# A change to a kernel

A Trainium2 kernel in raw Bass. Each change is traced through the code before it is run; then its result is given, and at the end why.

## The inputs

From the reference program:

~~~python
kernel_name = 'mk_hybrid_d1_jaxref_r4_891d67'
~~~

The reference program's inputs, by name, type and shape:

~~~text
L0_attn_a_x: float32 [8, 512, 256]
L0_attn_a_w_qkv: float32 [256, 3072]
L0_attn_a_w_out: float32 [1024, 256]
L0_attn_a_b_out: float32 [256]
L0_attn_b_w_aq: float32 [256, 8, 128]
L0_attn_b_w_ak: float32 [256, 8, 128]
L0_attn_b_w_av: float32 [256, 8, 128]
L0_attn_b_w_ao: float32 [8, 128, 256]
L0_ffn_norm_w: float32 [256]
L0_ffn_gate_w: float32 [8, 256]
L0_ffn_gate_b: float32 [8]
L0_ffn_mlp1_w: float32 [8, 512, 256]
L0_ffn_mlp1_b: float32 [8, 512]
L0_ffn_mlp2_w: float32 [8, 256, 256]
L0_ffn_mlp2_b: float32 [8, 256]
~~~

## The kernel

This version passes the check below. Parts that the changes do not touch are left out, as marked.

~~~python
from contextlib import ExitStack
import numpy as np
import concourse.bass as bass
from concourse import mybir
F32 = mybir.dt.float32
F32R = mybir.dt.float32r
I32 = mybir.dt.int32
U32 = mybir.dt.uint32
ALU = mybir.AluOpType
ACT = mybir.ActivationFunctionType
AX = mybir.AxisListType.X
NB, N, D = 8, 512, 256
TT = N // 128
NT = NB * TT
NU = NB * 8
E, HID = 8, 256
NS = 2 * NT + E - 1
# ... lines 18 to 21 left out
PARTS = ((0,), (1, 3), (2,))
LIMIT, ALPHA = 7.0, 1.702
EPS = float(np.finfo(np.float32).eps)
K1, L1 = 6, 40
L2 = NS - L1
# ... lines 27 to 37 left out
def program(nc, T):
# ... lines 39 to 43 left out
    with ctx:
        def sb(name, shape, dt=F32, c=ctx):
            return c.enter_context(nc.sbuf_tensor(name, shape, dt))
        bank = [ctx.enter_context(nc.psum_tensor(f"bank{i}", [128, 512], F32)) for i in range(8)]
# ... lines 48 to 52 left out
        w1hD, w1lD = dram("w1hD", [128, E, 1024]), dram("w1lD", [128, E, 1024])
# ... lines 54 to 60 left out
        ident = cst[:, C_ID:C_ID + 128]
# ... lines 62 to 72 left out
        w2 = sb("w2", [128, NT])
# ... lines 74 to 88 left out
        on = sb("on", [128, NSP], F32R)
# ... lines 90 to 109 left out
        d_w1s, p_w1, d_w1o, d_w, d_w2 = (sem(n) for n in ("d_w1s", "p_w1", "d_w1o", "d_w", "d_w2"))
# ... lines 111 to 117 left out
        class Phase:
            def __init__(self, s, nx):
                self.m_x, self.m_qk, self.m_v, self.m_s = (sem(n + s) for n in ("m_x", "m_qk", "m_v", "m_s"))
                self.m_t, self.m_o, self.m_y = (sem(n + s) for n in ("m_t", "m_o", "m_y"))
# ... lines 122 to 141 left out
        def top_two(e, q, piece, bt, lg, v8, i8, if8, dv):
# ... lines 143 to 167 left out
            else:
# ... lines 169 to 173 left out
                e.tensor_tensor(w2[:, g0:g0 + TT], w1[:, g0:g0 + TT], dv[:], ALU.mult).then_inc(q.v_w, 1)
# ... lines 175 to 227 left out
        def gather(e, ph, q, a):
            if a == 0:
                e.wait_ge(r_ls, 4 * ph + 2)
                e.wait_ge(q.d_h, 16 * K1)
                e.wait_ge(q.p_xs, NB - 2)
            if a == L1:
                e.wait_ge(r_ls, 4 * ph + 4)
                e.wait_ge(q.d_h, 16 * NB)
            if a > 3:
                e.wait_ge(f_x, NS * ph + a - 3)
            rows = hD[ph][0:K1 * N] if a < L1 else hD[ph]
            e.indirect_dma_start(Gs[ph][:, a % 4], None, rows, bass.IndirectOffsetOnAxis(
                ap=idx[:, a:a + 1], axis=0)).then_inc(d_g[a % 4], 16)
# ... lines 241 to 345 left out
        def attention_a():
            c = ExitStack()
            def b(name, shape, dt=F32):
                return sb(f"{name}_0", shape, dt, c)
# ... lines 350 to 353 left out
            with c:
# ... lines 355 to 357 left out
                W1h = W1A[:].rearrange("p x k n -> p x (k n)")
# ... lines 359 to 393 left out
                def tensor(e):
                    def turn4(src, kc, out, o=bank[7]):
                        for t in range(TT):
                            i = e.transpose(o[:, t * 128:(t + 1) * 128], src[:, t, kc * 128:(kc + 1) * 128], ident)
# ... lines 398 to 403 left out
                    def proj_qk(u, j):
# ... lines 405 to 421 left out
                        i.then_inc(q.m_qk, 1)
                    def proj_v(g, t):
                        bt, half = divmod(g, 2)
                        c0 = 2048 + half * 512
                        if bt == 0 and t == 0:
                            e.wait_ge(a_whi, SPLIT_AT[4 + half])
                            e.wait_ge(v_wlo, SPLIT_AT[4 + half])
                        if half == 0 and t == 0:
# ... lines 430 to 445 left out
                        o, ts = bank[v_bank(g, t)][:], slice(t * 128, (t + 1) * 128)
# ... lines 447 to 451 left out
                        i.then_inc(q.m_v, 1)
                    def scores(h, t):
# ... lines 454 to 456 left out
                        ts = slice(t * 128, w)
# ... lines 458 to 474 left out
                    def turn_p(h, part):
# ... lines 476 to 482 left out
                        for cc in PARTS[part]:
                            for t in range(cc, TT):
                                i = e.transpose(o[:, at:at + 128],
                                                P[:, h % 3, OFF[t] + cc * 128:OFF[t] + cc * 128 + 128], ident)
                                at += 128
                        i.then_inc(q.m_t, 1)
                    def attend(u):
# ... lines 490 to 503 left out
                        i.then_inc(q.m_o, 1)
                    def outproj(bt, half):
                        if half:
# ... lines 507 to 517 left out
                        if bt == 0 and half == 0:
                            e.wait_ge(d_wo, 16)
                        for t2 in range(2):
                            t = half * 2 + t2
# ... lines 522 to 558 left out
                    for u in range(NU):
                        bt, p = divmod(u, 8)
                        nx = bt + 1 < NB
                        for hl in range(2):
                            h = 2 * u + hl
                            if h + 2 < 2 * NU:
# ... lines 565 to 574 left out
                            if u + 2 + hl < NU:
# ... lines 576 to 605 left out
                def scalar(e):
                    def split(n):
                        cn, kc = SPLIT[n]
                        cs = slice(cn * 512, (cn + 1) * 512)
# ... lines 610 to 613 left out
                        e.copy(Wh[:, kc, cs], OT[:, n % 8]).then_inc(a_whi, 1)
                    def x_high(bt, kc):
                        e.wait_ge(q.m_x, turned(bt, kc))
                        if bt > 1 and kc == 0:
                            e.wait_ge(q.m_qk, 16 * bt - 16)
                            e.wait_ge(q.m_v, 8 * bt - 8)
                        e.copy(xTh[:, bt % 2, kc], x_bank(bt, kc)[:]).then_inc(q.a_xT, 1)
                    def high(u, j):
                        e.wait_ge(q.m_qk, 2 * u + j + 1)
# ... lines 623 to 626 left out
                        for hl in range(2):
                            own = slice(64 * hl, 64 * hl + 64)
                            e.copy((QS, KS)[j][own, u % 2, hl], bank[j][own, :]).then_inc(q.a_q, 1)
                    def exps(h):
# ... lines 631 to 634 left out
                        for t in range(TT):
                            ps = P[:, pb, OFF[t]:OFF[t] + (t + 1) * 128]
                            i = e.activation(ps, ps, ACT.Exp, bias=mn[:, pb, t:t + 1], scale=-1.0,
                                             accum_out=rs[:, pb, t:t + 1])
                        i.then_inc(q.a_exp, 1)
                    def copy_p(h, part):
                        n = flip(h, part)
                        cs = PARTS[part]
                        w = sum((TT - cc) * 128 for cc in cs)
                        e.wait_ge(q.m_t, n + 1)
                        if h > 1 and part == 0:
                            e.wait_ge(q.m_o, h // 2)
                        e.copy(PT[:, h % 2, PTO[cs[0]]:PTO[cs[0]] + w], bank[4 + n % 2][:, 0:w]).then_inc(q.a_pt, 1)
                    def heads(u):
                        e.wait_ge(q.m_o, u + 1)
# ... lines 650 to 667 left out
                    x_high(0, 0)
                    x_high(0, 1)
# ... lines 670 to 680 left out
                    for u in range(NU):
                        bt, p = divmod(u, 8)
                        nx = bt + 1 < NB
                        for hl in range(2):
# ... lines 685 to 692 left out
                            if h + 2 < 2 * NU:
                                exps(h + 2)
                            if u + 2 + hl < NU:
                                high(u + 2 + hl, 1 - hl)
                            if p in (1, 2) and hl == 0 and nx:
                                x_high(bt + 1, p - 1)
# ... lines 699 to 702 left out
                def vector(e):
                    def split(n):
                        cn, kc = SPLIT[n]
                        cs = slice(cn * 512, (cn + 1) * 512)
                        e.wait_ge(a_whi, n + 1)
                        e.tensor_tensor(Wl[:, kc, cs], OT[:, n % 8], Wh[:, kc, cs].bitcast(F32),
# ... lines 709 to 731 left out
                    def gate_in(bt, half):
                        if half == 0:
# ... lines 734 to 739 left out
                        for t in (2 * half, 2 * half + 1):
                            i = e.tensor_scalar(hh[:, t, 1:D], X[:, bt % 3, t, 1:D], mvs[:, 1, t, 0:1], r2[:, t:t + 1],
                                                ALU.subtract, ALU.mult)
                        if half:
                            i.then_inc(q.h_in, 1)
                    def x_low(bt, kc):
                        e.wait_ge(q.a_xT, turned(bt, kc))
                        e.tensor_tensor(xTl[:, bt % 2, kc], x_bank(bt, kc)[:], xTh[:, bt % 2, kc].bitcast(F32),
                                        ALU.subtract).then_inc(q.v_xT, 1)
                    def low(u, j):
                        k = u % 2
                        for hl in range(2):
                            own, other = (slice(64 * i, 64 * i + 64) for i in (hl, 1 - hl))
# ... lines 753 to 756 left out
                    def copy_k(u):
                        if u > 1:
                            e.wait_ge(q.m_s, 6 * u - 6)
                        for hl in range(2):
                            own, other = (slice(64 * i, 64 * i + 64) for i in (hl, 1 - hl))
                            e.wait_ge(q.a_q, 4 * u + 3 + hl)
                            e.tensor_copy(KS[other, u % 2, hl], KS[own, u % 2, hl].bitcast(F32)).then_inc(v_kd, 1)
                    def v_copy(g, t):
                        e.wait_ge(q.m_v, 4 * g + t + 1)
                        if g > 1 and t == 0:
                            e.wait_ge(q.m_o, 4 * g - 4)
                        e.tensor_copy(V[:, g % 2, t], bank[v_bank(g, t)][:]).then_inc(v_v, 1)
                    def maxima(h, t):
# ... lines 770 to 775 left out
                        e.tensor_tensor_reduce(out=P[:, pb, OFF[t]:OFF[t] + w], in0=score(h, t),
                                               in1=tab[:, 512 - w:512], scale=-SLOPES[h % 16], scalar=3e38, op0=ALU.add,
# ... lines 778 to 783 left out
                    def residual(bt, half):
                        k = bt % 3
                        e.wait_ge(q.m_y, 2 * bt + half + 1)
                        e.wait_ge(p_xb, 4 * bt + 4)
                        xh = X[:, k, 2 * half:2 * half + 2]
# ... lines 789 to 866 left out
                    x_low(0, 0)
                    x_low(0, 1)
# ... lines 869 to 892 left out
                    for u in range(NU):
                        bt, p = divmod(u, 8)
                        nx = bt + 1 < NB
                        for hl in range(2):
                            h = 2 * u + hl
                            n = h + 2
                            if n < 2 * NU:
# ... lines 900 to 906 left out
                            if p in (1, 2) and hl and nx:
                                x_low(bt + 1, p - 1)
                            if u + 2 < NU:
# ... lines 910 to 925 left out
                def gpsimd(e):
# ... lines 927 to 939 left out
                    def split_w1(i):
                        k = W1_ORDER[i]
                        raw, H = stage[:].rearrange("p a b -> p (a b)"), W1h[:, k % W1_STAY]
# ... lines 943 to 946 left out
                    def scale(h):
# ... lines 948 to 980 left out
                    scale(0)
                    for u in range(NU):
                        bt, p = divmod(u, 8)
                        scale(2 * u + 1)
                        if u == NU - 1:
                            for a in range(4):
                                gather(e, 0, q, a)
                        else:
                            scale(2 * u + 2)
# ... lines 990 to 1009 left out
                def sync(e):
# ... lines 1011 to 1015 left out
                    def fetch_x(n):
                        e.dma_start(X[:, n % 3], T["x"][n].rearrange("(t p) d -> p t d", p=128)).then_inc(q.d_x[n % 3], 16)
                    fetch_x(0)
                    e.dma_start(cst[:], T["c_cst"]).then_inc(d_cst, 16)
                    e.dma_start(bout[:], T["b_out"].partition_broadcast(128)).then_inc(d_cst, 16)
                    for n in range(12):
                        cn, kc = SPLIT[n]
                        if n == 8:
                            e.dma_start(tab[:], T["tab"][0]).then_inc(d_tab, 16)
                            e.dma_start(nw[:], T["norm_w"]).then_inc(d_gw, 16)
                            e.dma_start(gw[:], T["gate_wT"]).then_inc(d_gw, 16)
                            e.dma_start(gb[:], T["gate_b"].partition_broadcast(128)).then_inc(d_gw, 16)
                            e.dma_start(nw0[:], T["norm_w"][0, 0:1].partition_broadcast(128)).then_inc(d_gw, 16)
                            e.dma_start(gw0[:], T["gate_wT"][0, 0].partition_broadcast(128)).then_inc(d_gw, 16)
                            e.dma_start(WO[:], T["wo"][0]).then_inc(d_wo, 16)
                        if n >= 8:
                            e.wait_ge(v_wlo, n - 7)
                        e.dma_start(OT[:, n % 8], T["qkv"][0][:, kc, cn * 512:(cn + 1) * 512]).then_inc(d_st[n % 8], 16)
                    fetch_x(1)
                    fetch_x(2)
                    e.dma_start(stage[:, 0, 0:48], T["mlp_b"]).then_inc(d_b0, 16)
                    e.wait_ge(p_qs, 4)
                    e.dma_start(first_rows, T["w1"][0, :, 0:512]).then_inc(d_b0, 16)
# ... lines 1039 to 1048 left out
                    for bt in range(NB):
# ... lines 1050 to 1056 left out
                        if bt == 0:
                            e.wait_ge(d_b1, 48)
                            for i, k in enumerate(W1_ORDER):
                                if i:
                                    e.wait_ge(d_w1o, 32 * i)
                                e.dma_start(stage[:].rearrange("p a b -> p (a b)"), T["w1"][:, k]).then_inc(d_w1s, 16)
                                e.dma_start(share[:, 0:512], w0D[k].partition_broadcast(128)).then_inc(d_w1s, 16)
                                e.wait_ge(p_w1, 2 * i + 1)
                                e.dma_start(w1hD[:, k], W1h[:, k % W1_STAY].bitcast(F32)).then_inc(d_w1o, 16)
                                e.wait_ge(p_w1, 2 * i + 2)
                                e.dma_start(w1lD[:, k], stage[:].rearrange("p a b -> p (a b)")).then_inc(d_w1o, 16)
# ... lines 1068 to 1070 left out
                            e.dma_start(w1hD[0:1, :, 0:512], first[0]).then_inc(d_w1o, 16)
                            e.dma_start(w1lD[0:1, :, 0:512], first[1]).then_inc(d_w1o, 16)
                    e.wait_ge(d_w1o, 32 * E + 48)
                    e.wait_ge(q.m_qk, 2 * NU)
                    e.wait_ge(q.m_v, 64)
                    return store, None
            return (tensor, scalar, vector, gpsimd, sync), q
        def attention_b(experts_finals, q_a):
            c = ExitStack()
            def b(name, shape, dt=F32):
                return sb(f"{name}_1", shape, dt, c)
            q = Phase("b", 3)
# ... lines 1083 to 1089 stand in the diff
                xn = b("xn", [128, TT, D])
                P = b("P", [128, 2, WIDE])
                xTh = b("xTh", [128, 2, 512], F32R)
                xTl = b("xTl", [128, 2, 512], F32R)
                rp = b("rp", [128, 2, 2, 512])
                rf = b("rf", [128, 2, 512])
                yg = b("yg", [128, 4, 2, D])
                V = b("V", [128, 2, TT, 512])
                PT = b("PT", [128, 2, WIDE])
                xl = b("xl", [128, TT, D])
                mn, rs, rc = (b(n, [128, 2, 4]) for n in ("mn", "rs", "rc"))
                reach(R2 + 48 * 1024, "gap_1", c)
# ... lines 1102 to 1123 left out
                def tensor(e):
                    def turn4(src, kc, out, o=bank[7]):
                        for t in range(TT):
                            i = e.transpose(o[:, t * 128:(t + 1) * 128], src[:, t, kc * 128:(kc + 1) * 128], ident)
# ... lines 1128 to 1138 left out
                    def proj_qk(u, j):
# ... lines 1140 to 1156 left out
                        i.then_inc(q.m_qk, 1)
                    def proj_v(g, t):
                        bt, half = divmod(g, 2)
                        c0 = 2048 + half * 512
                        if bt == 0 and t == 0:
                            e.wait_ge(a_whi, 12 + SPLIT_AT[4 + half])
                            e.wait_ge(v_wlo, 12 + SPLIT_AT[4 + half])
                        if half == 0 and t == 0:
# ... lines 1165 to 1169 left out
                        o, ts = v_bank(g, t)[:], slice(t * 128, (t + 1) * 128)
# ... lines 1171 to 1175 left out
                        i.then_inc(q.m_v, 1)
                    def proj_v_first(g):
                        for kc, t in ((0, 0), (0, 1), (1, 0), (1, 1), (0, 2), (1, 2), (0, 3), (1, 3)):
# ... lines 1179 to 1185 left out
                            o, ts = v_bank(g, t)[:], slice(t * 128, (t + 1) * 128)
# ... lines 1187 to 1189 left out
                            if kc:
                                i.then_inc(q.m_v, 1)
# ... lines 1192 to 1199 left out
                    def scores(u, t):
                        k = u % 2
                        w = (t + 1) * 128
                        ts = slice(t * 128, w)
                        o = score(u, t)
                        if t == 3:
                            e.wait_ge(q.a_q, 2 * u + 2)
                            e.wait_ge(p_lo, 2 * u + 2)
# ... lines 1208 to 1220 left out
                    def turn_p(u, part):
# ... lines 1222 to 1230 left out
                        for cc in PARTS[part]:
                            for t in range(cc, TT):
                                i = e.transpose(o[:, at:at + 128],
                                                P[:, u % 2, OFF[t] + cc * 128:OFF[t] + cc * 128 + 128], ident)
                                at += 128
                        i.then_inc(q.m_t, 1)
                    def attend(u):
# ... lines 1238 to 1248 left out
                        i.then_inc(q.m_o, 1)
                    def outproj(bt, half):
                        if half:
# ... lines 1252 to 1260 left out
                        if bt == 0 and half == 0:
                            e.wait_ge(d_wo, 32)
                        for t2 in range(2):
                            t = half * 2 + t2
# ... lines 1265 to 1283 left out
                    keep_warm(e, ident, 30)
                    for t in range(TT):
                        e.wait_ge(q.v_xn, t + 1)
                        for kc in range(2):
                            i = e.transpose(bank[7 - 7 * kc][:, t * 128:(t + 1) * 128], xn[:, t, kc * 128:(kc + 1) * 128], ident)
# ... lines 1289 to 1301 left out
                    for u in range(NU):
                        bt, p = divmod(u, 8)
                        nx = bt + 1 < NB
                        if u + 1 < NU:
# ... lines 1306 to 1330 left out
                        if u + 3 < NU:
# ... lines 1332 to 1350 left out
                def scalar(e):
                    def x_high(bt, kc):
                        e.wait_ge(q.m_x, turned(bt, kc))
                        if bt:
                            e.wait_ge(q.m_qk, 16 * bt)
                            e.wait_ge(q.m_v, 8 * bt)
                        e.copy(xTh[:, kc], bank[7 - 7 * kc][:]).then_inc(q.a_xT, 1)
# ... lines 1358 to 1363 left out
                    def v_copy(g, t):
                        e.wait_ge(q.m_v, 4 * g + t + 1)
                        if g > 1 and t == 0:
                            e.wait_ge(q.m_o, 4 * g - 4)
                        e.copy(V[:, g % 2, t], v_bank(g, t)[:]).then_inc(a_v, 1)
                    def exps(u, half):
                        pb = u % 2
                        if half == 0:
# ... lines 1372 to 1374 left out
                        for t in (2 * half, 2 * half + 1):
                            ps = P[:, pb, OFF[t]:OFF[t] + (t + 1) * 128]
                            i = e.activation(ps, ps, ACT.Exp, bias=mn[:, pb, t:t + 1], scale=-1.0,
                                             accum_out=rs[:, pb, t:t + 1])
                        if half:
                            i.then_inc(q.a_exp, 1)
                    def scale(u):
                        e.wait_ge(q.v_rc, u + 1)
                        for t in range(TT):
                            ps = P[:, u % 2, OFF[t]:OFF[t] + (t + 1) * 128]
                            i = e.activation(ps, ps, ACT.Copy, scale=rc[:, u % 2, t:t + 1])
                        i.then_inc(q.n_p, 1)
                    def copy_p(u, part):
                        n = 3 * u + part
                        cs = PARTS[part]
                        w = sum((TT - cc) * 128 for cc in cs)
                        e.wait_ge(q.m_t, n + 1)
                        if u > 1 and part == 0:
                            e.wait_ge(q.m_o, u - 1)
                        e.copy(PT[:, u % 2, PTO[cs[0]]:PTO[cs[0]] + w], bank[4 + n % 2][:, 0:w]).then_inc(q.a_pt, 1)
                    def heads(u):
                        e.wait_ge(q.m_o, u + 1)
# ... lines 1397 to 1399 left out
                    def gate_in(bt):
# ... lines 1401 to 1407 left out
                        for t in range(TT):
                            i = e.activation(hh[:, t, 1:D], xl[:, t, 1:D], ACT.Copy, scale=r2[:, t:t + 1])
# ... lines 1410 to 1415 left out
                    def weigh(bt):
                        e.wait_ge(d_yg, 32 * bt)
                        for t in range(TT):
                            for j in range(2):
                                g = bt * TT + t
                                i = e.activation(yg[:, t, j], yg[:, t, j], ACT.Copy, scale=(w1, w2)[j][:, g:g + 1])
# ... lines 1422 to 1426 left out
                    x_high(0, 0)
                    x_high(0, 1)
# ... lines 1429 to 1436 left out
                    scale(0)
                    for u in range(NU):
# ... lines 1439 to 1441 left out
                        if p == 5 and nx:
                            x_high(bt + 1, 1)
# ... lines 1444 to 1447 left out
                        if u + 2 < NU:
# ... lines 1449 to 1451 left out
                        v = u + 3 < NU and (u + 3) % 4 == 0
                        if v:
                            v_copy((u + 3) // 4, 0)
                        if u + 1 < NU:
# ... lines 1456 to 1458 left out
                        if u + 1 < NU:
# ... lines 1460 to 1463 left out
                        if u + 1 < NU:
                            scale(u + 1)
# ... lines 1466 to 1474 left out
                        if p == 4 and nx:
                            x_high(bt + 1, 0)
                    return gate_in, gate_high, ratio
                def vector(e):
                    def combine(bt, n):
# ... lines 1480 to 1489 left out
                        e.scalar_tensor_tensor(x, yg[:, t, j], (w1, w2)[j][:, g:g + 1], x, ALU.mult,
                                               ALU.add).then_inc(v_cb, 1)
                    def stats(w, bt, t):
                        if bt == 0 and w == 0:
                            e.wait_ge(v_cb, 2 * t + 2)
                        elif t == 0 and w == 0:
                            if bt < 2:
                                e.wait_ge(v_cb, 8 * bt + 8)
                            else:
                                e.wait_ge(p_cb, 8 * bt - 8)
# ... lines 1500 to 1524 left out
                    def x_low(bt, kc):
                        e.wait_ge(q.a_xT, turned(bt, kc))
                        e.tensor_tensor(xTl[:, kc], bank[7 - 7 * kc][:], xTh[:, kc].bitcast(F32),
                                        ALU.subtract).then_inc(q.v_xT, 1)
                    def rope(u, j):
                        o, r = bank[j], rp[:, j]
                        e.wait_ge(q.m_qk, 2 * u + j + 1)
# ... lines 1532 to 1538 left out
                    def maxima(u, t):
# ... lines 1540 to 1543 left out
                        e.tensor_tensor_reduce(out=P[:, pb, OFF[t]:OFF[t] + w], in0=score(u, t),
                                               in1=tab[:, 0, 512 - w:512], scale=-1.0 / 128, scalar=3e38, op0=ALU.add,
# ... lines 1546 to 1551 left out
                    def residual(bt, half):
                        e.wait_ge(q.m_y, 2 * bt + half + 1)
                        xh = X[:, bt % 3, 2 * half:2 * half + 2]
# ... lines 1555 to 1616 left out
                    x_low(0, 0)
                    x_low(0, 1)
# ... lines 1619 to 1626 left out
                    for u in range(NU):
                        bt, p = divmod(u, 8)
                        nx = bt + 1 < NB
                        if u + 1 < NU:
                            for t in (3, 2, 1, 0):
                                maxima(u + 1, t)
                                if p == 5 and nx and t in (2, 0):
                                    x_low(bt + 1, 1 - t // 2)
# ... lines 1635 to 1639 left out
                        if u + 1 < NU and (v or u + 3 >= NU):
                            invert(u + 1)
                        if u + 3 < NU:
# ... lines 1643 to 1651 left out
                def gpsimd(e):
# ... lines 1653 to 1676 left out
                    def combine(bt):
                        e.wait_ge(q.d_x[bt % 3], 16 * (bt // 3) + 16)
                        e.wait_ge(a_yw, bt - 1)
                        for j in range(2):
                            for t in range(TT):
                                x = X[:, bt % 3, t]
                                if j:
                                    e.wait_ge(p_cb, 8 * (bt - 2) + t + 1)
                                e.tensor_tensor(x, x, yg[:, t, j], ALU.add).then_inc(p_cb, 1)
                    def rope(u, j):
                        e.wait_ge(v_rp, 2 * u + j + 1)
                        if u:
                            e.wait_ge(q.a_q, 2 * (u - 1) + j + 1)
                            e.wait_ge(p_lo, 2 * (u - 1) + j + 1)
                        e.tensor_tensor(rf[:, j], rp[:, j, 0], rp[:, j, 1], ALU.add).then_inc(p_rf, 1)
                    def low(u):
                        for j, (H, L) in enumerate(((Qh, Ql), (Kh, Kl))):
# ... lines 1694 to 1696 left out
                            e.tensor_tensor(L[:, u % 2], rf[:, j], H[:, u % 2].bitcast(F32), ALU.subtract).then_inc(p_lo, 1)
# ... lines 1698 to 1708 left out
                    for u in range(NU):
                        bt, p = divmod(u, 8)
                        if u + 2 < NU:
# ... lines 1712 to 1719 left out
                        if u + 3 < NU:
# ... lines 1721 to 1724 left out
                        if u == NU - 1:
                            for a in range(4):
                                gather(e, 1, q, a)
# ... lines 1728 to 1736 left out
                def fetch(e, bt):
# ... lines 1738 to 1744 left out
                    else:
                        e.wait_ge(p_cb, 8 * bt - 16)
# ... lines 1747 to 1752 left out
                def sync(e):
# ... lines 1754 to 1769 left out
                    e.dma_start(tab[:], T["tab"][1]).then_inc(d_tab, 16)
# ... lines 1771 to 1785 left out
        d_br = sem("d_br")
        d_y = [sem(f"d_y{i}") for i in range(4)]
        a_fx, v_fx, f_up, v_gl, a_sg, v_ac = (
            sem(n) for n in ("a_fx", "v_fx", "f_up", "v_gl", "a_sg", "v_ac"))
        f_a, a_at, f_dn, a_y = (sem(n) for n in ("f_a", "a_at", "f_dn", "a_y"))
        d_end, a_fin, v_fin, d_xr = (sem(n) for n in ("d_end", "a_fin", "v_fin", "d_xr"))
        def experts(ph, q):
            c = ExitStack()
            last = ph == 1
            T0 = ph * NS
            BL = NB - 1
            def b(name, shape, dt=F32):
                return sb(f"{name}f_{ph}", shape, dt, c)
            with c:
                def weights():
                    return b("W1l", [128, E, 2, 512], F32R), b("W2", [128, E, 2, D])
                if not last:
                    W1l, W2 = weights()
                    W1h = W1A
# ... lines 1805 to 1811 stand in the diff
                if last:
                    reach(PB + 36 * 1024, "gap_2", c)
                    W1h = b("W1h", [128, E, 2, 512], F32R)
                    reach(PB + 72 * 1024, "gap_3", c)
                    xr = b("xr", [128, NB, TT, D])
                    reach(R2, "gap_4", c)
                    W1l, W2 = weights()
                    rooms = []
                    for w, n in ((W1h, 4), (W1l, 4)):
                        wide = w[:].bitcast(F32).rearrange("p x k n -> p (x k n)")
                        rooms += [wide[:, i * 2048:(i + 1) * 2048] for i in range(n)]
                    rooms = [m.rearrange("p (j t d) -> p j t d", j=2, t=TT) for m in rooms]
                else:
                    assert nc.sbuf_base <= R2
                    Wh, Wl = WhB, WlB
# ... lines 1827 to 1832 stand in the diff
                    e.wait_ge(q.m_x, 2 * NB)
                def tensor(e, late):
                    outproj, gate_turn, gate_logits = late
                    def flip_x(a):
                        o = bank[2]
                        e.wait_ge(d_g[a % 4], 16 * (ph * ((NS + 3 - a % 4) // 4) + a // 4 + 1))
                        if a == 0:
                            e.wait_ge(q.v_mx, (8, 4)[ph] * NU)
                        else:
                            e.wait_ge(v_fx, T0 + a)
                        for kc in range(2):
# ... lines 1844 to 1860 stand in the diff
                            wh = W1h[:, ex, kc].rearrange("p x n -> p (x n)")
                            wl = W1l[:, ex, kc].rearrange("p x n -> p (x n)")
                            e.matmul(o[:], XTh[:, k, kc], wh, start=kc == 0, stop=False)
                            e.matmul(o[:], XTh[:, k, kc], wl, start=False, stop=False)
# ... lines 1865 to 1882 stand in the diff
                        r = e.value_load(etab[0:1, a:a + 1], min_val=0, max_val=E - 1)
                        ex = bass.ds(r, 1)
                        e.matmul(o, on[:, a:a + 1].broadcast_to([128, 128]), BR[:], start=True, stop=False)
                        for kc in range(2):
                            i = e.matmul(o, AT[:, k, kc], W2[:, ex, kc].rearrange("p x n -> p (x n)"), start=False,
                                         stop=kc == 1)
                        i.then_inc(f_dn, 1)
                    flip_x(0)
# ... lines 1891 to 1904 stand in the diff
                        if a == 0:
                            outproj(BL, 1)
                        elif a == 7:
                            gate_turn(BL, 0)
                        elif a == 8:
                            gate_turn(BL, 1)
                        elif a == 9:
                            gate_logits(BL)
                        elif a == 14:
                            e.wait_ge(q.v_lg, NB)
                            rank(e, ph, BL)
                        elif a == 17:
                            e.wait_ge(r_op, 2 * (NB * ph + NB) - 1)
                            tally(e, ph, 1)
                        elif a == 31:
                            pick(e, ph, 1)
                def scalar(e, late):
                    gate_in, gate_high, ratio = late
                    def x_high(a):
                        k = a % 2
                        src = bank[2][:, 0:256].rearrange("p (a b) -> p a b", a=2)
                        e.wait_ge(f_x, T0 + a + 1)
                        if a > 1:
                            e.wait_ge(f_up, T0 + a - 1)
# ... lines 1929 to 1937 stand in the diff
                        e.wait_ge(f_a, T0 + a + 1)
                        if a > 1:
                            e.wait_ge(f_dn, T0 + a - 1)
                        e.copy(AT[:, k], src).then_inc(a_at, 1)
                    def y_copy(a):
                        e.wait_ge(f_dn, T0 + a + 1)
                        if a > 3:
                            e.wait_ge(d_y[a % 4], 16 * (ph * ((NS + 3 - a % 4) // 4) + a // 4))
                        e.copy(Y[:, a % 4], bank[4 + a % 2][:, 0:D]).then_inc(a_y, 1)
                    def split(n):
                        cn, kc = SPLIT[n]
                        cs = slice(cn * 512, (cn + 1) * 512)
                        if n == 0:
                            e.wait_ge(q.m_o, NU)
                            e.wait_ge(q.m_y, 2 * NB)
                        e.wait_ge(d_st[n % 2], 16 * (n // 2) + 48)
                        e.copy(Wh[:, kc, cs], stage[:, n % 2]).then_inc(a_whi, 1)
                    scores_over(e)
                    x_high(0)
                    x_high(1)
# ... lines 1958 to 1973 stand in the diff
                        elif a == 7:
                            gate_high(BL, 0)
                        elif a == 8:
                            gate_high(BL, 1)
                        elif a == 12:
                            ratio(BL)
                    if last:
                        for bt in range(NB):
                            for t in range(TT):
                                g = bt * TT + t
                                if t == 0:
                                    e.wait_ge(d_st[bt], STAGED[bt] + 32)
                                y1 = rooms[bt][:, 1, t]
                                e.activation(y1, y1, ACT.Copy, scale=w2[:, g:g + 1]).then_inc(a_fin, 1)
                def vector(e, late):
                    residual, stats, gather_stats, normal, gate_in, top = late
                    def x_low(a):
                        k = a % 2
                        src = bank[2][:, 0:256].rearrange("p (a b) -> p a b", a=2)
# ... lines 1993 to 1999 stand in the diff
                        e.tensor_scalar(li[:, k], o[:, HID:2 * HID], LIMIT, -LIMIT, ALU.min, ALU.max).then_inc(v_gl, 1)
                        e.wait_ge(v_gl, g0 + 2)
# ... lines 2002 to 2009 stand in the diff
                        cs = slice(cn * 512, (cn + 1) * 512)
                        e.wait_ge(a_whi, 12 + n + 1)
                        e.tensor_tensor(Wl[:, kc, cs], stage[:, n % 2], Wh[:, kc, cs].bitcast(F32),
                                        ALU.subtract).then_inc(v_wlo, 1)
                    def behind(a):
                        if a == 0:
                            residual(BL, 1)
                        elif a == 1:
                            for t in range(TT):
                                stats(1, BL, t)
                            gather_stats(1, BL)
# ... lines 2021 to 2036 left out
                            route(e, q, ph, BL, 3)
                            route(e, q, ph, BL, 4)
                        elif 18 <= a < 18 + LIST_PIECES[1] // 2:
                            listing(e, ph, 1, 2 * (a - 18))
                            listing(e, ph, 1, 2 * (a - 18) + 1)
                        elif a in (32, 33):
                            for piece in range(3):
                                places(e, ph, 1, 3 * (a - 32) + piece)
                    scores_over(e)
                    e.memset(BR[:].bitcast(F32), 0.0).then_inc(v_set, 1)
                    x_low(0)
# ... lines 2048 to 2062 stand in the diff
                            y0, y1 = rooms[bt][:, 0], rooms[bt][:, 1]
                            e.wait_ge(d_xr, 16 * NB)
                            e.wait_ge(d_st[bt], STAGED[bt] + 32)
                            for t in range(TT):
                                g = bt * TT + t
                                e.scalar_tensor_tensor(xr[:, bt, t], y0[:, t], w1[:, g:g + 1], xr[:, bt, t], ALU.mult,
                                                       ALU.add).then_inc(v_fin, 1)
                            e.wait_ge(v_fin, 5 * bt + 4)
                            e.wait_ge(a_fin, TT * bt + TT)
                            e.tensor_tensor(xr[:, bt], xr[:, bt], y1, ALU.add).then_inc(v_fin, 1)
                def gpsimd(e, late):
                    deviation, mean_square, residual = late
                    def scatter(a):
                        e.wait_ge(a_y, T0 + a + 1)
                        e.indirect_dma_start(yD[ph], bass.IndirectOffsetOnAxis(ap=place[:, a:a + 1], axis=0), Y[:, a % 4],
                                             None).then_inc(d_y[a % 4], 16)
                    scores_over(e)
                    for n in range(4):
# ... lines 2081 to 2091 stand in the diff
                            deviation(1, BL)
                            mean_square(BL)
                        elif a == 7:
                            residual(BL)
                        scatter(a)
                def all_chosen(e):
                    for k in range(4):
                        e.wait_ge(d_y[k], 16 * (ph + 1) * ((NS + 3 - k) // 4))
                def sync(e, late):
                    store, store_r = late
                    def flat(w):
                        return w.bitcast(F32).rearrange("p x k n -> p x (k n)")
                    if not last:
                        e.dma_start(flat(W1l[:]), w1lD).then_inc(d_w, 16)
# ... lines 2106 to 2117 stand in the diff
                        e.dma_start(flat(W1h[:, 2:5]), w1hD[:, 2:5]).then_inc(d_w, 16)
                    scores_over(e)
                    e.wait_ge(v_set, ph + 5)
                    for i in range(2):
                        rows = BR[8 * i:8 * i + 8].bitcast(F32)
                        e.dma_start(rows, bD[i:i + 1, E * 512:].rearrange("a (x n) -> (a x) n", x=E)).then_inc(d_br, 16)
                    store(BL)
                    if last:
                        e.wait_ge(q.p_xs, NB)
                        e.wait_ge(q.d_r, 16 * NB)
                        for bt in range(NB):
                            if bt == NB // 2:
                                fetch_ids(e, ph, 1)
                            e.wait_ge(f_up, T0 + (14 + 3 * bt if bt < NB // 2 else 32 + 4 * bt))
                            e.dma_start(xr[:, bt], rDv[1][bt]).then_inc(d_xr, 16)
                    else:
                        e.wait_ge(q.m_lg, NB)
                        for n in range(12):
# ... lines 2136 to 2140 left out
                            e.dma_start(stage[:, n % 2], T["qkv"][1][:, kc, cn * 512:(cn + 1) * 512]).then_inc(d_st[n % 2], 16)
                        e.dma_start(WO[:], T["wo"][1]).then_inc(d_wo, 16)
                    if last:
                        all_chosen(e)
                        e.wait_ge(f_up, T0 + NS)
                        e.wait_ge(f_dn, T0 + NS)
# ... lines 2147 to 2149 left out
                        outv = T["out"].rearrange("b (t p) d -> b p t d", p=128)
# ... lines 2151 to 2154 left out
                finals = [(f_dn, T0 + NS), (a_y, T0 + NS), (v_ac, T0 + NS), (v_wlo, 24), (d_wo, 32)]
                finals += [(d_y[k], 16 * (ph + 1) * ((NS + 3 - k) // 4)) for k in range(4)]
# ... lines 2157 to 2193 left out
def constants():
# ... lines 2195 to 2214 left out
    half = 64
    dims = np.arange(half, dtype=f)
    freq = np.power(f(10000.0), -dims / f(half)).astype(f)
    rad = np.arange(N, dtype=f)[:, None] * freq[None, :]
    cos, sin = np.cos(rad).astype(f).T, np.sin(rad).astype(f).T
# ... lines 2220 to 2224 left out
def kernel(**inputs):
# ... lines 2226 to 2240 left out
    arrays["norm_w"] = _np.ascontiguousarray(g["ffn_norm_w"].reshape(2, 128).T)
    arrays["gate_wT"] = rows(_np.ascontiguousarray(g["ffn_gate_w"].T))
    arrays["gate_b"] = g["ffn_gate_b"]
    m1 = g["ffn_mlp1_w"].reshape(E, HID, 2, D).transpose(0, 2, 1, 3).reshape(E, 2 * HID, 2, 128)
    arrays["w1"] = _np.ascontiguousarray(m1.transpose(3, 0, 2, 1).reshape(128, E, 4 * HID))
    m2 = g["ffn_mlp2_w"].reshape(E, D, 2, 128)
    arrays["w2"] = _np.ascontiguousarray(m2.transpose(3, 0, 2, 1))
    b1 = g["ffn_mlp1_b"].reshape(E, HID, 2).transpose(0, 2, 1).reshape(-1)
# ... lines 2249 to 2262 left out
~~~

## The check

Each version is built for the chip and then run in the instruction-level simulator with its race detector on. The run must end, and the outputs must be finite and agree with the reference within bounds. A version can fail by a data race, a semaphore race, a deadlock, NaN or inf, wrong values, a read of memory that it has not written, or a refusal by the build. The simulator fills memory that was never written with NaN and refuses most reads of bytes that still belong to an earlier tile.

## Change 1, to the kernel above

~~~diff
--- before.py
+++ after.py
@@ -1083,7 +1083,7 @@
             a_v, v_rp, p_rf, p_lo = sem("a_v"), sem("v_rp"), sem("p_rf"), sem("p_lo")
             d_tab, d_yg, v_cb = sem("d_tabb"), sem("d_yg"), sem("v_cb")
             a_yw, p_cb = sem("a_yw"), sem("p_cb")
-            q.p_lo = p_lo
+            q.p_lo, q.p_cb = p_lo, p_cb
             with c:
                 Qh, Ql, Kh, Kl = (b(f"q{i}", [128, 2, 512], F32R) for i in range(4))
                 tab = b("tab", [128, 3, 512])
@@ -1805,7 +1805,7 @@
                     reach(PB + 80 * 1024, "gap_6", c)
                 XTh = b("XTh", [128, 2, 2, 128], F32R)
                 XTl = b("XTl", [128, 2, 2, 128], F32R)
-                gl, li, sg, ac = (b(n, [128, 2, HID]) for n in ("gl", "li", "sg", "ac"))
+                gl, li, sg, ac = (b(n, [128, 3, HID]) for n in ("gl", "li", "sg", "ac"))
                 AT = b("AT", [128, 2, 2, 128])
                 Y = b("Y", [128, 4, D])
                 BR = b("BR", [128, D], F32R)
@@ -1827,6 +1827,8 @@
                 reach(q.spare, f"gap_7{ph}", c)
                 G = b("G", [128, 4, D])
                 Gs.append(G)
+                def up_bank(a):
+                    return bank[(0, 1, 6)[a % 3]]
                 def scores_over(e):
                     e.wait_ge(q.m_s, (6, 3)[ph] * NU)
                     e.wait_ge(q.v_mx, (8, 4)[ph] * NU)
@@ -1844,17 +1846,16 @@
                             i = e.transpose(o[:, kc * 128:(kc + 1) * 128], G[:, a % 4, kc * 128:(kc + 1) * 128], ident)
                         i.then_inc(f_x, 1)
                     def up(a):
-                        k, o = a % 2, bank[a % 2]
+                        k, o = a % 2, up_bank(a)
                         if a == 0:
                             e.wait_ge(r_et, 2 * ph + 1)
                             e.wait_ge(p_w1, 2 * E)
-                            e.wait_ge(d_w, (32, 96)[ph])
-                            e.wait_ge(d_br, 32 * ph + 32)
+                            e.wait_ge(d_w, (32, 208)[ph])
                         if a == L1:
                             e.wait_ge(r_et, 2 * ph + 2)
                         e.wait_ge(v_fx, T0 + a + 1)
-                        if a > 1:
-                            e.wait_ge(v_gl, 3 * (T0 + a - 2) + 2)
+                        if a > 2:
+                            e.wait_ge(v_gl, 3 * (T0 + a - 3) + 2)
                         r = e.value_load(etab[0:1, a:a + 1], min_val=0, max_val=E - 1)
                         ex = bass.ds(r, 1)
                         for kc in range(2):
@@ -1865,18 +1866,19 @@
                             i = e.matmul(o[:], XTl[:, k, kc], wh, start=False, stop=kc == 1)
                         i.then_inc(f_up, 1)
                     def flip_a(a):
-                        k, o = a % 2, bank[3]
+                        o = bank[3]
                         e.wait_ge(v_ac, T0 + a + 1)
                         if a:
                             e.wait_ge(a_at, T0 + a)
                         for kc in range(2):
-                            i = e.transpose(o[:, kc * 128:(kc + 1) * 128], ac[:, k, kc * 128:(kc + 1) * 128], ident)
+                            i = e.transpose(o[:, kc * 128:(kc + 1) * 128], ac[:, a % 3, kc * 128:(kc + 1) * 128], ident)
                         i.then_inc(f_a, 1)
                     def down(a):
                         k, o = a % 2, bank[4 + a % 2][:, 0:D]
                         if a == 0:
-                            e.wait_ge(d_w2, 16 * ph + 16)
+                            e.wait_ge(d_w2, (16, 112)[ph])
                             e.wait_ge(q.a_pt, (6, 3)[ph] * NU)
+                            e.wait_ge(d_br, 32 * ph + 32)
                         e.wait_ge(a_at, T0 + a + 1)
                         if a > 1:
                             e.wait_ge(a_y, T0 + a - 1)
@@ -1891,14 +1893,16 @@
                     flip_x(1)
                     up(0)
                     up(1)
+                    flip_x(2)
                     outproj(BL, 0)
-                    flip_x(2)
+                    up(2)
+                    flip_x(3)
                     flip_a(0)
                     for a in range(NS):
+                        if a + 4 < NS:
+                            flip_x(a + 4)
                         if a + 3 < NS:
-                            flip_x(a + 3)
-                        if a + 2 < NS:
-                            up(a + 2)
+                            up(a + 3)
                         if a + 1 < NS:
                             flip_a(a + 1)
                         down(a)
@@ -1929,9 +1933,9 @@
                         e.copy(XTh[:, k], src).then_inc(a_fx, 1)
                     def gate(a):
                         e.wait_ge(v_gl, 3 * (T0 + a) + 1)
-                        if a > 1:
-                            e.wait_ge(v_ac, T0 + a - 1)
-                        e.activation(sg[:, a % 2], gl[:, a % 2], ACT.Sigmoid, scale=ALPHA).then_inc(a_sg, 1)
+                        if a > 2:
+                            e.wait_ge(v_ac, T0 + a - 2)
+                        e.activation(sg[:, a % 3], gl[:, a % 3], ACT.Sigmoid, scale=ALPHA).then_inc(a_sg, 1)
                     def turned(a):
                         k = a % 2
                         src = bank[3][:, 0:256].rearrange("p (a b) -> p a b", a=2)
@@ -1958,16 +1962,18 @@
                     gate(0)
                     gate(1)
                     x_high(2)
+                    gate(2)
+                    x_high(3)
                     turned(0)
                     for a in range(NS):
-                        if a + 3 < NS:
-                            x_high(a + 3)
+                        if a + 4 < NS:
+                            x_high(a + 4)
                         if a % 4 == 2 and a > 17 and a // 4 <= 15 and not last:
                             split(a // 4 - 4)
                         if a + 1 < NS:
                             turned(a + 1)
-                        if a + 2 < NS:
-                            gate(a + 2)
+                        if a + 3 < NS:
+                            gate(a + 3)
                         y_copy(a)
                         if a == 4 and last:
                             gate_in(BL)
@@ -1993,7 +1999,7 @@
                         e.wait_ge(a_fx, T0 + a + 1)
                         e.tensor_tensor(XTl[:, k], src, XTh[:, k].bitcast(F32), ALU.subtract).then_inc(v_fx, 1)
                     def act(a):
-                        k, o = a % 2, bank[a % 2]
+                        k, o = a % 3, up_bank(a)
                         g0 = 3 * (T0 + a)
                         e.wait_ge(f_up, T0 + a + 1)
                         e.tensor_scalar(gl[:, k], o[:, 0:HID], LIMIT, None, ALU.min).then_inc(v_gl, 1)
@@ -2002,8 +2008,8 @@
                         e.scalar_tensor_tensor(li[:, k], li[:, k], 1.0, gl[:, k], ALU.add, ALU.mult).then_inc(v_gl, 1)
                         e.wait_ge(v_gl, g0 + 3)
                         e.wait_ge(a_sg, T0 + a + 1)
-                        if a > 1:
-                            e.wait_ge(f_a, T0 + a - 1)
+                        if a > 2:
+                            e.wait_ge(f_a, T0 + a - 2)
                         e.tensor_tensor(ac[:, k], li[:, k], sg[:, k], ALU.mult).then_inc(v_ac, 1)
                     def split(n):
                         cn, kc = SPLIT[n]
@@ -2048,15 +2054,17 @@
                     x_low(1)
                     act(0)
                     act(1)
+                    x_low(2)
                     residual(BL, 0)
-                    x_low(2)
+                    act(2)
+                    x_low(3)
                     for a in range(NS):
                         if a % 4 == 2 and a > 17 and a // 4 <= 15 and not last:
                             split(a // 4 - 4)
+                        if a + 4 < NS:
+                            x_low(a + 4)
                         if a + 3 < NS:
-                            x_low(a + 3)
-                        if a + 2 < NS:
-                            act(a + 2)
+                            act(a + 3)
                         behind(a)
                     if last:
                         for bt in range(NB):
@@ -2081,11 +2089,12 @@
                         put_ids(e, ph, BL - 1, n)
                     gather(e, ph, q, 4)
                     gather(e, ph, q, 5)
+                    gather(e, ph, q, 6)
                     for n in range(4, 8):
                         put_ids(e, ph, BL - 1, n)
                     for a in range(NS):
-                        if a + 6 < NS:
-                            gather(e, ph, q, a + 6)
+                        if a + 7 < NS:
+                            gather(e, ph, q, a + 7)
                         if 16 <= a < 28 and a % 3 != 0:
                             put_ids(e, ph, BL, (a - 16) - (a - 16 + 1) // 3)
                         if a == 2:
@@ -2106,12 +2115,22 @@
                         e.dma_start(flat(W1h[:, W1_STAY:E]), w1hD[:, W1_STAY:E]).then_inc(d_w, 16)
                         e.dma_start(W2[:], T["w2"]).then_inc(d_w2, 16)
                     else:
-                        e.wait_ge(q.m_qk, 2 * NU)
-                        e.dma_start(flat(W1l[:]), w1lD).then_inc(d_w, 16)
-                        e.dma_start(W2[:], T["w2"]).then_inc(d_w2, 16)
-                        for x in ((0, 2), (5, 8)):
-                            x = slice(*x)
-                            e.dma_start(flat(W1h[:, x]), w1hD[:, x]).then_inc(d_w, 16)
+                        e.wait_ge(q.m_v, 8 * NB)
+                        e.dma_start(flat(W1l[:, 2:6:3]), w1lD[:, 2:6:3]).then_inc(d_w, 16)
+                        for x in (0, 6):
+                            e.dma_start(W2[:, x:x + 2], T["w2"][:, x:x + 2]).then_inc(d_w2, 16)
+                        e.wait_ge(q.p_cb, 8 * (NB - 2))
+                        e.dma_start(flat(W1h[:, 5:7]), w1hD[:, 5:7]).then_inc(d_w, 16)
+                        for half, units in ((0, NU - 4), (1, NU)):
+                            cs = slice(512 * half, 512 * half + 512)
+                            e.wait_ge(q.m_qk, 2 * units)
+                            for x in (0, 3, 6):
+                                e.dma_start(W1l[:, x:x + 2, half].bitcast(F32), w1lD[:, x:x + 2, cs]).then_inc(d_w, 16)
+                            for x in (2 + half, 4 + half):
+                                e.dma_start(W2[:, x], T["w2"][:, x]).then_inc(d_w2, 16)
+                        e.dma_start(flat(W1h[:, 0:2]), w1hD[:, 0:2]).then_inc(d_w, 16)
+                        e.wait_ge(q.m_o, NU - 4)
+                        e.dma_start(flat(W1h[:, 7:8]), w1hD[:, 7:8]).then_inc(d_w, 16)
                         store_r(BL - 1)
                         e.wait_ge(q.a_q, 2 * NU)
                         e.wait_ge(q.p_lo, 2 * NU)
~~~

### Trace

1. The diff in order.
- `q.p_cb` is exported from attention_b.
- `gl, li, sg, ac` go from 2 to 3 slots, 1 KiB more each.
- `up_bank(a)` gives banks 0, 1, 6.
- `up`: d_w target 96 becomes 208, the d_br wait moves to `down`, and the v_gl wait goes back 3 instead of 2.
- `flip_a` reads `ac[a % 3]`. `down` waits d_w2 at 112 in phase 1, plus d_br.
- Tensor, scalar, vector: up, gate and act run 3 ahead, flip_x, x_high and x_low 4 ahead. gpsimd gathers run 7 ahead.
- Sync, phase 1: W1l, W1h and W2 loads are cut up and start earlier, behind m_v, p_cb, m_qk and m_o.

2. d_w. Phase 0 gives 32. Phase 1 gives W1l[2,5] 16, W1h 5:7 16, 2 x 3 W1l halves 96, W1h 0:2 16, W1h 7:8 16, W1h 2:5 16: 176, total 208. d_w2: 16 + 32 + 2 x 32 = 112. Coverage: W1l {2,5} plus {0,1,3,4,6,7}, both halves; W2 {0,1,6,7,2,4,3,5}; W1h {5,6,0,1,7,2,3,4}. All eight each time. The waits take full totals, so DMA completion order does not matter.

3. Shapes. `W1l[:, x:x+2, half]` is [128,2,512] against `w1lD[:, x:x+2, cs]`, also [128,2,512]; half 0 is kc 0, columns 0:512 of the flat row. `W1l[:, 2:6:3]` names experts 2 and 5 and flattens to [128,2,1024]. `W2[:, x]` is [128,2,256] against the same slice of T["w2"]. All partition dims are dim 0. Legal.

4. What do the early W1l/W2 loads overwrite? In the last phase they start at R2 and fill 48 KiB, and attention_b reaches R2 + 48 KiB. Phase 0 asserts its base at or below R2 with WhB, WlB beyond. The declaration of these is left out; 24 KiB each, Wh then Wl, fits. Then Wh kc0 has q/k columns at 0-8 KiB and v at 8-12, kc1 q/k at 12-20 and v at 20-24; Wl the same from 24. W1l expert 2 is 8-12 and expert 5 is 20-24: v only. W2 experts 0,1 are 32-36 and 6,7 are 44-48: v only. `q.m_v` at 64 is eight per batch times 8, all projections, so these close.

5. The halves after `m_qk >= 2 * (NU - 4)`: units 0..59 are done, leaving heads 4..7 of the last batch. With 128 columns per head these use Q columns 512:1024 and K columns 1536:2048. W1l expert 0 half 0 is columns 0:512, expert 1 half 0 is 1024:1536, with the same pattern for 3,4 and 6,7. W2 expert 2 (36-38 KiB) is columns 0:512, expert 4 is 1024:1536. None is still needed. Half 1 waits for all 128. The Trainium skill's tensor engine page has matmuls complete in program order, so the counts imply earlier reads are finished.

6. W1h sits at PB + 36 KiB. Attention_b from PB, in printed order: Q/K 16, tab 6, xn 4, P 10 (36), xTh/xTl to 44, rp to 52, rf to 56, yg to 64, V to 80. W1h 5:7 is 56-64, exactly yg: the last yg reader is the Pool combine, 8 increments for each of batches 2..7, 48, and `8 * (NB - 2)` is 48. W1h 0:2 is xTh/xTl, whose matmul reads end with m_qk 128 and m_v 64. W1h 7 is 64-68, in V[0]. The last even g is 14, units 56..59, done at m_o 60 = NU - 4. Closed. W1h 2:5 (rp, rf) stays behind a_q and p_lo.

7. Ring of three. `up(3)` overwrites bank 0 after v_gl 2, after both tensor_scalar reads of act(0). `gate(3)` writes sg[0] after v_ac 1. `act(3)` writes ac[0] after f_a 1, after flip_a(0). gl[0] was read by gate(0), whose a_sg vector waited for, and by its own op, waited at v_gl 3. XTh[a % 2]: x_high(a) waits f_up a-1, so up(a-2) is over. XTl follows through a_fx. Middle trip a=20: up(23) waits v_gl 3*20+2. Last: a=NS-4 issues up(NS-1), with flip_x stopping one trip earlier.

8. Start-up order. Tensor: flip_x(2), outproj(BL,0), up(2), flip_x(3), flip_a(0), flip_x(4). Vector: x_low(2), residual(BL,0), act(2), x_low(3). Scalar: x_high(2), gate(2), x_high(3), turned(0). flip_x(3) needs v_fx 3, from x_low(2), ahead of residual. x_high(3) needs f_x 4 and f_up 2. flip_x(4) needs v_fx 4, which needs act(2), which needs up(2): issued earlier. No cycle.

9. Gathers. gather(6) waits f_x 3, met by flip_x(2), now before outproj. gather(40) comes at Pool trip 33 and waits r_ls 4, whose last part vector gives in `behind(33)`. Does Pool starve vector? Trip 33 of vector needs x_low(37) (gather 37 went out at trip 30) and act(36). y_copy(32) needs scatter(28). All past, so vector gets through and the gather is released.

10. d_br moved: only `down` reads BR, and its wait at a=0 precedes the first matmul using BR. Good.

11. Space and overlay. Phase 1, from PB: XTh 2, XTl 2, four at 3 = 12, AT 2, Y 4, BR 1: 23 KiB, below the reach at 36. Phase 0, from PB + 80: ends at 103. The phase-1 layout puts xr at 72-104 below R2, so R2 is at least PB + 104 and the assert holds. In phase 1 BR now lies at 22-23 KiB, on xn. Is xn still read? `scores_over` waits m_x at 2*NB, all transposes of xn. Whether the late `mean_square` or `normal` uses xn as scratch stands in left-out lines. In phase 0 bytes 99-103 are newly covered, and which attention_a tile sat there is also left out.

12. Bank 6. Flips, downs and ups leave 6 and 7 for outproj and the gate and routing work. turn4's default is bank 7. The bank of attend and outproj is left out. up(2) comes after outproj(BL,0), which needs the head outputs already copied out of their bank, so an attend bank of 6 is released. The late uses of 6 cannot be excluded from the printed lines.

13. xr prefetch: f_up 14 is now reached at tensor trip 10 rather than 11. xr[0:4] covers 72-88, V[1] and PT, dead by then; xl at 90-94 is covered at f_up 48 and later, far past gate_in at 4. Closed.

14. Weighing: counts, coverage, ring distances and waits agree. The riskiest new access is the half-0 W1l load over still live weights, closed by `e.wait_ge(q.m_qk, 2 * units)` and the column map. What remains is unseen: late users of bank 6 and of the newly covered bytes. The forecast is a pass, with a data race as the main alternative.

Verdict before the run: it passes the check (chance of passing: 73 in 100).

### Result

The version passed the check. It also gave the right result on a Trainium2 chip.

## Why change 1 passed

A near version failed with a data race:

~~~text
RaceCondition: Single-core race (core 0)
WRITE(W1hf_1) without proper synchronization with prior op READ(V_1) which is PE instruction #8487, but this WRITE is only synchronized with PE instructions through #8473. The current op is SDMA packets on HWDGE queue of SP (qSPDynamicHW) engines 0,1,2,3,4,5,6,7,8,9,10,11,12,13,14,15 (#155 on engine 0).
Prior Instruction I-14986 :  PE Matmult wait:S[a_ob]>=57 out=[dt.float32@bank6_set:[[512, 128], [1, 512]]] in=[dt.float32@PT_1_set+1280:[[2560, 128], [1, 512]], dt.float32@V_1_set+128:[[4096, 128], [1, 128]]] start_tensor_calc=True stop_tensor_calc=False tile_size=(128, 128) tile_position=(0, 0) 
[cut]
~~~

From that version to this one:

~~~diff
--- before.py
+++ after.py
@@ -1851,5 +1851,5 @@
                             e.wait_ge(r_et, 2 * ph + 1)
                             e.wait_ge(p_w1, 2 * E)
-                            e.wait_ge(d_w, (32, 192)[ph])
+                            e.wait_ge(d_w, (32, 208)[ph])
                         if a == L1:
                             e.wait_ge(r_et, 2 * ph + 2)
@@ -2121,5 +2121,5 @@
                             e.dma_start(W2[:, x:x + 2], T["w2"][:, x:x + 2]).then_inc(d_w2, 16)
                         e.wait_ge(q.p_cb, 8 * (NB - 2))
-                        e.dma_start(flat(W1h[:, 5:8]), w1hD[:, 5:8]).then_inc(d_w, 16)
+                        e.dma_start(flat(W1h[:, 5:7]), w1hD[:, 5:7]).then_inc(d_w, 16)
                         for half, units in ((0, NU - 4), (1, NU)):
                             cs = slice(512 * half, 512 * half + 512)
@@ -2130,4 +2130,6 @@
                                 e.dma_start(W2[:, x], T["w2"][:, x]).then_inc(d_w2, 16)
                         e.dma_start(flat(W1h[:, 0:2]), w1hD[:, 0:2]).then_inc(d_w, 16)
+                        e.wait_ge(q.m_o, NU - 4)
+                        e.dma_start(flat(W1h[:, 7:8]), w1hD[:, 7:8]).then_inc(d_w, 16)
                         store_r(BL - 1)
                         e.wait_ge(q.a_q, 2 * NU)
~~~

The easiest place to break is the early load of `W1h` expert 7 over `V`. `W1h` starts at `PB + 36 * 1024` with 4 KiB per expert, so experts 5 and 6 fill 56 to 64 KiB, exactly `yg`. Expert 7 fills 64 to 68 KiB, the first half of `V[:, 0]`. `e.wait_ge(q.p_cb, 8 * (NB - 2))` shows that Pool's adds from `yg` are over, but says nothing about `attend`.

The near version loaded `W1h[:, 5:8]` behind that wait. Its message names a DMA write of `W1hf_1` against PE #8487, a read at `V_1_set+128`: slot 0, t 0, second 128 columns. With `wait:S[a_ob]>=57` this is likely `attend` of unit 57. The write was ordered only through PE #8473.

Here expert 7 has its own load behind `e.wait_ge(q.m_o, NU - 4)`, 60 units. The last slot-0 group is 14, units 56 to 59, so its reads are done; the Trainium skill's tensor engine page has matmuls complete in program order. The extra DMA raises the `d_w` target from 192 to 208. The rule, from the message and the code: a load over an earlier tile that compute instructions read must wait for the last such reader of every byte it covers.

The trace in hindsight. The forecast was right. Step 6 decided it: it placed expert 7 at 64 to 68 KiB in `V[0]` and closed it with m_o 60, the pair the near version raced on. Step 2's 208 and 112 recount correctly.

Step 12 is false in "Flips, downs and ups leave 6 and 7": flips use 2 and 3, downs 4 and 5, ups 0, 1 and 6, leaving only 7. The bank it called left out is printed in the message: the attend matmul writes `bank6`. Its release argument rested on the unprinted body of `outproj`.

Step 4 guessed the place of `WhB` and `WlB`, and step 9 guessed who raises `r_ls`. Step 11 bounded `R2` from the printed sizes and `reach` calls, and left open which tiles the newly covered bytes touch. The pass settles the doubts about bank 6 and the newly covered bytes for the simulator's race check; the chip result was also right.

To carry over. When an early weight load is cut to fit dead tiles of the previous phase, map each slice in bytes and check that its wait covers the last reader of every byte it covers; where it spills into one more tile, a wait must cover the last reader of those bytes too, and where that adds a DMA, the completion total must be recounted.
